# A change to a kernel

A Trainium2 kernel in Tile. Each change is traced through the code before it is run; then its result is given, and at the end why.

## The kernel

This version passes the check below.

~~~python
from contextlib import ExitStack
import concourse.bass as bass
import concourse.tile as tile
from concourse import mybir
from concourse.bass import ts
from concourse.masks import make_identity
from concourse._compat import with_exitstack
F32 = mybir.dt.float32
AF = mybir.ActivationFunctionType
ALU = mybir.AluOpType
AX = mybir.AxisListType
PSUM = bass.MemoryType.PSUM
DRAM = bass.MemoryType.DRAM
P = 128
EPS = 1e-5
GW = 512
TG = GW // P
A11, A12, A22, S1, S2, S3, S4 = range(7)
DONE = (0, 3, 2, 1)
class Pump:
    def __init__(self):
        self.jobs = []
        self.later = []
        self.rate = 1
        self.gate = None
        self.owed = 0
    def add(self, gen):
        self.jobs.append(gen)
    def defer(self, gen, gap, gap2=None, need=True):
        self.later.append([gap, gap if gap2 is None else gap2, gen, need, True])
    def mark(self):
        self.gate = self.jobs[-1] if self.jobs else None
    def pass_mark(self):
        while self.gate in self.jobs:
            self.step(1)
        self.flush(False)
    def flush(self, all=True):
        for job in list(self.later):
            if all or job[3]:
                for _ in job[2]:
                    pass
                self.later.remove(job)
    def tick(self, idle=False):
        for job in list(self.later):
            job[0] -= 0.5 if idle and job[4] else 1
            if job[0] <= 0:
                job[0], job[4] = job[1], False
                if next(job[2], "done") == "done":
                    self.later.remove(job)
    def step(self, n=1):
        self.owed += n
        n, self.owed = int(self.owed), self.owed - int(self.owed)
        while n > 0 and (self.jobs or self.later):
            try:
                idle = not self.jobs
                if not idle:
                    next(self.jobs[0])
                n -= 1
                self.tick(idle)
            except StopIteration:
                self.jobs.pop(0)
    def drain(self):
        while self.jobs:
            self.step(1)
        self.flush()
@with_exitstack
def kernel_body(
    ctx: ExitStack,
    tc: tile.TileContext,
    x: bass.AP,
    xT: bass.AP,
    slices: bass.AP,
    blocks: bass.AP,
    emb: bass.AP,
    embT: bass.AP,
    w_l0: bass.AP,
    b_l0: bass.AP,
    w_l1: bass.AP,
    w_self: bass.AP,
    w_neigh: bass.AP,
    b_l2: bass.AP,
    w_l3: bass.AP,
    b_l3: bass.AP,
    out: bass.AP,
):
    nc = tc.nc
    N = x.shape[0] * x.shape[1]
    BF = x.shape[2]
    D = emb.shape[2]
    F = b_l0.shape[1]
    B = BF // F
    NT = N // P
    NG = N // GW
    NP = B // 2
    DH = D // 2
    RING = 4
    BLK = TG * GW
    big = ctx.enter_context(tc.tile_pool(name="big", bufs=1))
    const = ctx.enter_context(tc.tile_pool(name="const", bufs=1))
    small = ctx.enter_context(tc.tile_pool(name="small", bufs=1))
    ring = ctx.enter_context(tc.tile_pool(name="ring", bufs=RING))
    ring2 = None
    sums = ctx.enter_context(tc.tile_pool(name="sums", bufs=1))
    dram = ctx.enter_context(tc.tile_pool(name="dram", bufs=1, space=DRAM))
    t1T = dram.tile([NP, P, N], F32, tag="t1T", name="t1T")
    pump = Pump()
    first = ExitStack()
    xy = big.tile([P, NT, 2, BF], F32, tag="xy", name="xy")
    comb = [dram.tile([8, P, BLK], F32, tag=f"comb{q}", name=f"comb{q}") for q in range(7)]
    def slice_chunk(ns, j, parts=1):
        a = ring.tile([P, TG, NG, P], F32, tag="a", name="a")
        for c in range(parts):
            m = ts(c, TG // parts)
            nc.sync.dma_start(a[:, m], slices[ns, j][:, m])
        return a
    chunks = {}
    chunks[0, 0] = slice_chunk(0, 0, TG)
    for t in range(TG):
        nc.scalar.dma_start(xy[:, t, 0, :], x[:, t, :])
    for j in range(1, NG):
        tq = slice(j * TG, (j + 1) * TG)
        nc.sync.dma_start(xy[:, tq, 0, :], x[:, tq, :])
        chunks[0, j] = slice_chunk(0, j)
    ident = const.tile([P, P], F32, tag="ident", name="ident")
    make_identity(nc, ident)
    W1A, W1B, W2N, W2S, W3X, W3A, W3AA = range(7)
    wd = const.tile([P, 7, P], F32, tag="wd", name="wd")
    w3o = const.tile([P, 2, F], F32, tag="w3o", name="w3o")
    w2o = const.tile([P, 2, F], F32, tag="w2o", name="w2o")
    b2 = const.tile([P, F], F32, tag="b2", name="b2")
    b3 = const.tile([P, F], F32, tag="b3", name="b3")
    def xcol(slot, t, p):
        return xy[:, t, slot, ts(p, 2 * F)]
    loads = 0
    banks = 0
    p_mm2 = None
    def load(q, s):
        nonlocal loads
        loads += 1
        pool = ring2 if ring2 is not None and loads > RING and loads % (RING + 3) > RING else ring
        a = pool.tile([P, TG, TG, P], F32, tag="a", name="a")
        if q in (A11, A12, A22) and s < 4:
            i, j = {A11: (0, 0), A12: (0, 2), A22: (2, 2)}[q]
            nc.sync.dma_start(a, blocks[i + s // 2, j + s % 2])
        else:
            nc.sync.dma_start(a, comb[q][s].rearrange("p (n m c) -> p n m c", n=TG, m=TG))
        return a
    def product(src, feature, between=None, rate=1, own=None, pin=False):
        def quarter(h, c):
            return xy[:, h * NT // 2 : (h + 1) * NT // 2, src, c * 4 * F : (c + 1) * 4 * F]
        def add(out, a, b, op=ALU.add):
            nc.vector.tensor_tensor(out, a, b, op)
            return out
        def new_t():
            return sums.tile([P, NT // 2, 4 * F], F32, tag="T", name="T", bufs=3)
        def new_c():
            return sums.tile([P, 4, GW], F32, tag="C", name="C", bufs=4)
        def inner(q, b, finish, early=None):
            b11, b12, b21, b22 = (
                b[:, hm * TG : (hm + 1) * TG, ts(hc, 2 * F)] for hm in range(2) for hc in range(2)
            )
            def new():
                return sums.tile([P, TG, 2 * F], F32, tag="t", name="t", bufs=5)
            t1 = add(new(), b12, b11, ALU.subtract)
            t2 = add(new(), b22, t1, ALU.subtract)
            t3 = add(new(), b22, b12, ALU.subtract)
            t4 = add(new(), b21, t2, ALU.subtract)
            def mul(ps, s, xb, start, stop=True):
                a = load(q, s)
                for m in range(TG):
                    nc.tensor.matmul(
                        ps, xb[:, m, :], a[:, :, m, :], start=(start and m == 0),
                        stop=(m == TG - 1), skip_group_check=True,
                    )
                pump.step(pump.rate)
            def bank(n):
                nonlocal banks
                banks += 1
                pool = p_mm if p_mm2 is None or banks % 3 else p_mm2
                return pool.tile([P, GW], F32, tag="mm", name=f"mm{n}")
            pa, pb = bank("a"), bank("b")
            mul(pa, 0, b11, True)
            p1 = sums.tile([P, GW], F32, tag="p1", name="p1")
            nc.scalar.copy(p1, pa)
            if early is not None:
                early(2, p1)
            mul(pb, 5, t2, True)
            u2 = add(sums.tile([P, GW], F32, tag="u2", name="u2"), pb, p1)
            if early is not None:
                early(1, u2)
            mul(pa, 1, b21, False)
            finish(0, pa, None)
            mul(pb, 6, t3, False)
            u3 = add(sums.tile([P, GW], F32, tag="u3", name="u3"), pb, p1)
            if early is not None:
                early(3, u3)
            pc = bank("c")
            mul(pc, 4, t1, True)
            finish(3, pc, u3)
            mul(pb, 3, t4, False)
            finish(2, pb, p1)
            mul(pc, 7, b22, False)
            finish(1, pc, u2)
        def fresh(c):
            def finish(blk, ps, plus):
                if plus is None:
                    nc.scalar.copy(c[:, blk, :], ps)
                else:
                    add(c[:, blk, :], ps, plus)
            return finish,
        def onto(c, base, give=None, then=None):
            def early(blk, plus):
                add(c[:, blk, :], base[:, blk, :], plus)
            def finish(blk, ps, plus):
                add(c[:, blk, :], ps, (base if plus is None else c)[:, blk, :])
                if give is not None:
                    hand_over(c, *give, blk)
                if then is not None:
                    then(blk)
            return finish, early
        def hand_over(c, ih, ch, blk):
            pump.add(feature(2 * ih + blk // 2, 2 * ch + blk % 2, c[:, blk, :]))
        def prior(ih, ch):
            if own is not None:
                for blk in DONE:
                    pump.add(own(2 * ih + blk // 2, 2 * ch + blk % 2))
        b11, b12, b21, b22 = (quarter(h, c) for h in range(2) for c in range(2))
        pump.pass_mark()
        u, v = new_c(), new_c()
        t1 = new_t()
        sub = nc.vector.tensor_tensor(t1, b12, b11, ALU.subtract)
        if pin:
            tc.keep_in_program_order(sub)
        inner(A11, b11, *fresh(u))
        inner(S1, t1, *fresh(v))
        pump.drain()
        pump.rate = rate
        if between is not None:
            between()
        t2 = new_t()
        sub = nc.vector.tensor_tensor(t2, b22, t1, ALU.subtract)
        if pin:
            tc.keep_in_program_order(sub)
        prior(0, 0)
        c = new_c()
        inner(A12, b21, *onto(c, u, (0, 0)))
        t3 = new_t()
        sub = nc.vector.tensor_tensor(t3, b22, b12, ALU.subtract)
        if pin:
            tc.keep_in_program_order(sub)
        t4 = add(new_t(), b21, t2, ALU.subtract)
        prior(0, 1)
        prior(1, 0)
        c = new_c()
        inner(S2, t2, *onto(u, u, then=lambda blk: add(c[:, blk], u[:, blk], v[:, blk])))
        inner(S4, b22, *onto(c, c, (0, 1)))
        pump.mark()
        prior(1, 1)
        def last(blk):
            add(v[:, blk], v[:, blk], u[:, blk])
            hand_over(v, 1, 1, blk)
        inner(S3, t3, *onto(u, u, then=last))
        inner(A22, t4, *onto(u, u, (1, 0)))
    def to_nodes(dst, pool, tiles, p, hT):
        pt = pool.tile([P, TG, P], F32, tag="pt", name="pt_n")
        for k in range(TG):
            nc.tensor.transpose(pt[:, k, :], hT[:, ts(k, P)], ident)
        nc.scalar.copy(xy[:, tiles, dst, ts(p, 2 * F)], pt)
    def layernorm(i, p0, n, slot, mean=False, store=False, pool_sq=False):
        cols = slice(p0 * 2 * F, (p0 + n) * 2 * F)
        tiles = slice(i * TG, (i + 1) * TG)
        shape = [P, TG, 2 * n, F]
        v = xy[:, tiles, slot, cols].rearrange("p t (b f) -> p t b f", f=F)
        def new(tag, shape=shape[:3], bufs=1):
            return small.tile(shape, F32, tag=f"{tag}{n}", name=tag, bufs=bufs)
        if mean:
            sm = new("sm")
            nc.vector.tensor_reduce(sm, v, AX.X, ALU.add)
            nc.vector.scalar_tensor_tensor(
                v, sm.unsqueeze(3).to_broadcast(shape), -1.0 / F, v, ALU.mult, ALU.add
            )
        if n == 1:
            sq = sums.tile([P, TG, 2, F], F32, tag="t", name="sq1", bufs=5)
        else:
            sq = small.tile([P, TG, 4, F], F32, tag="sq", name="sq")
        if pool_sq:
            nc.gpsimd.tensor_tensor(sq, v, v, ALU.mult)
        else:
            nc.scalar.activation(sq, v, AF.Square)
        yield
        ss = new("ss")
        tc.keep_in_program_order(nc.vector.tensor_reduce(ss, sq, AX.X, ALU.add))
        nc.vector.tensor_scalar(ss, ss, 1.0 / F, EPS, ALU.mult, ALU.add)
        rs = new("rs")
        nc.vector.reciprocal(rs, ss)
        nc.scalar.activation(rs, rs, AF.Sqrt)
        nw = new("nw")
        nc.vector.tensor_tensor(nw, rs, rs, ALU.mult)
        nc.vector.scalar_tensor_tensor(nw, nw, -0.5, ss, ALU.mult, ALU.mult)
        nc.vector.scalar_tensor_tensor(rs, nw, 1.5, rs, ALU.add, ALU.mult)
        nc.vector.tensor_tensor(v, v, rs.unsqueeze(3).to_broadcast(shape), ALU.mult)
        if store:
            for k in range(n):
                nc.sync.dma_start(out[:, p0 + k, tiles], xy[:, tiles, slot, ts(p0 + k, 2 * F)])
        yield
    def then(feature, slot, single=(), gap=0, after=None, **kw):
        seen = set()
        def both(i, p, hT):
            yield from feature(i, p, hT)
            seen.add((i, p))
            if (i // 2, p // 2) in single:
                yield from layernorm(i, p, 1, slot, **kw)
            elif (i, p ^ 1) in seen:
                norm = layernorm(i, p - p % 2, 2, slot, **kw)
                if gap:
                    pump.defer(norm, gap, need=i < NG // 2)
                else:
                    yield from norm
                if after is not None:
                    for k in range(2):
                        pump.defer(after(i, p - p % 2 + k), 4 + k, 2, i < NG // 2)
        return both
    if True:
        l0 = first.enter_context(tc.tile_pool(name="l0", bufs=1))
        e_sb = l0.tile([P, NT, D], F32, tag="e_sb", name="e_sb")
        nc.gpsimd.dma_start(e_sb, emb)
        wn = l0.tile([P, 3, D, F], F32, tag="wn", name="wn")
        def center(w, half=slice(0, P)):
            shape = list(w.shape)
            m = small.tile([P, shape[1]], F32, tag="wm", name="wm")[half]
            nc.vector.tensor_reduce(m, w, AX.X, ALU.add)
            nc.vector.scalar_tensor_tensor(
                w, m.unsqueeze(2).to_broadcast(shape), -1.0 / F, w, ALU.mult, ALU.add
            )
        def load_weights():
            for k in range(2):
                nc.sync.dma_start(wn[k * F : (k + 1) * F], w_l0.rearrange("n i d o -> i n d o"))
            nc.gpsimd.memset(wd, 0.0)
            w3 = l0.tile([P, 5, F], F32, tag="s", name="w3", bufs=2)
            for k in range(2):
                half = slice(k * F, (k + 1) * F)
                for i, src in ((W1A, w_l1[0]), (W1B, w_l1[1]), (W2N, w_neigh), (W2S, w_self)):
                    nc.sync.dma_start(wd[half, i, half], src)
                nc.sync.dma_start(w3[half], w_l3.rearrange("(k i) o -> i k o", i=F))
            nc.sync.dma_start(b2, b_l2.to_broadcast([P, F]))
            nc.sync.dma_start(b3, b_l3.to_broadcast([P, F]))
            return w3
        def sum_weights(w3):
            nc.vector.tensor_tensor(wn[:, 0], wn[:, 0], wn[:, 2], ALU.subtract)
            nc.vector.tensor_scalar(wn[:, 2], wn[:, 2], 2.0, None, ALU.mult)
            for k in range(2):
                half = slice(k * F, (k + 1) * F)
                nc.vector.tensor_tensor(wd[half, W3A, half], w3[half, 1], w3[half, 3], ALU.add)
                nc.vector.tensor_tensor(w3[half, 2], w3[half, 2], w3[half, 4], ALU.add)
                nc.vector.tensor_tensor(wd[half, W3X, half], w3[half, 0], w3[half, 2], ALU.subtract)
                nc.vector.tensor_scalar(wd[half, W3AA, half], w3[half, 2], 2.0, None, ALU.mult)
            for k in range(2):
                half = slice(k * F, (k + 1) * F)
                center(wd[half, W2N:, half], half)
            for w in (W2S, W3X):
                nc.vector.tensor_tensor(wd[:, w, :], wd[:, w, :], ident, ALU.add)
            center(wn.rearrange("p n d o -> p (n d) o"))
            for k in range(2):
                half = slice(k * F, (k + 1) * F)
                for n, w in enumerate((W3A, W3X)):
                    nc.vector.tensor_copy(w3o[half, n], wd[half, w, half])
                for n, w in enumerate((W2N, W2S)):
                    nc.vector.tensor_copy(w2o[half, n], wd[half, w, half])
            center(b2.unsqueeze(1))
            center(b3.unsqueeze(1))
        def prepare(ns, ch):
            ch = [c.rearrange("p m i n -> p i m n") for c in ch]
            def add(out, a, b, op=ALU.add):
                nc.vector.tensor_tensor(out, a, b, op)
            def kept(tag, shape, bufs):
                s = sums.tile([P, *shape, GW], F32, tag=tag, name="s" + ("i" if tag == "C" else "o"), bufs=bufs)
                n = "ab"[: len(shape)]
                return s, s.rearrange(f"p {' '.join(n)} (m n) -> p {' '.join(n)} m n", m=TG)
            def keep(q, s0, src):
                dst = comb[q][s0 : s0 + src.shape[1]].rearrange("s p (n c) -> p s n c", n=TG)
                nc.gpsimd.dma_start(dst[:, :, ns], src)
            def inner(q, q00, q01, q10, q11):
                flat, s = kept("C", (4,), 4)
                add(s[:, 0], q10, q11)
                add(s[:, 1], s[:, 0], q00, ALU.subtract)
                add(s[:, 2], q00, q10, ALU.subtract)
                add(s[:, 3], q01, s[:, 1], ALU.subtract)
                keep(q, 4, flat)
            def raw(I, J):
                return [ch[2 * J + b][:, 2 * I + a] for a in range(2) for b in range(2)]
            def outer(a, b, op):
                flat, s = kept("T", (2, 2), 3)
                for c in range(2):
                    add(s[:, :, c], a(c), b(c), op)
                return flat
            def rq(I, J):
                return lambda c: ch[2 * J + c][:, 2 * I : 2 * I + 2]
            def sq(s):
                return lambda c: s[:, :, c].rearrange("p a (m n) -> p a m n", m=TG)
            def put(q, s):
                flat = s.rearrange("p a b c -> p (a b) c")
                keep(q, 0, flat[:, :2])
                keep(q, 3, flat[:, 3:])
                inner(q, *(flat[:, k].rearrange("p (m n) -> p m n", m=TG) for k in range(4)))
            inner(A11, *raw(0, 0))
            inner(A12, *raw(0, 1))
            inner(A22, *raw(1, 1))
            s1 = outer(rq(1, 0), rq(1, 1), ALU.add)
            put(S1, s1)
            s2 = outer(sq(s1), rq(0, 0), ALU.subtract)
            put(S2, s2)
            s4 = outer(rq(0, 1), sq(s2), ALU.subtract)
            put(S4, s4)
            s3 = outer(rq(0, 0), rq(1, 0), ALU.subtract)
            put(S3, s3)
        with tc.tile_pool(name="p_n", bufs=4, space=PSUM) as p_n, tc.tile_pool(
            name="p_tn", bufs=2, space=PSUM
        ) as p_tn, tc.tile_pool(name="p_b", bufs=1, space=PSUM) as p_b:
            rise = p_tn.tile([P, TG, P], F32, tag="pt", name="rise")
            for k in range(8):
                nc.tensor.matmul(rise[:, k % TG, :], ident, ident, start=True, stop=True)
            bias0 = sums.tile([D, F], F32, tag="p1", name="bias0")
            nc.scalar.dma_start(bias0, b_l0)
            pb = p_b.tile([P, NT, F], F32, tag="pb", name="pb")
            eT = [l0.tile([D, GW], F32, tag="xT" if g < 2 else "tT", name="eT", bufs=2) for g in range(NG)]
            for g in range(NG):
                nc.scalar.dma_start(eT[g], embT[:, ts(g, GW)])
            def biases():
                for t in range(NT):
                    tc.keep_in_program_order(nc.tensor.matmul(
                        pb[:, t, :], eT[t // TG][:, ts(t % TG, P)], bias0, start=True, stop=True
                    ))
                    if t % TG == TG - 1:
                        yield
            for ns in range(TG):
                tiles = slice(ns, NT, TG)
                ps = [p_n.tile([P, GW], F32, tag="mm", name="ps_n") for p in range(NP)]
                ch = [chunks.pop((ns, j)) for j in range(NG)]
                prepare(ns, ch)
                if ns == 1:
                    sum_weights(w3)
                for j in range(NG):
                    steps = [(p, m) for p in range(NP) for m in range(TG)]
                    if ns == 0 and j == 0:
                        steps = [(p, m) for m in range(TG) for p in range(NP)]
                    for k, (p, m) in enumerate(steps):
                        mm = nc.tensor.matmul(
                            ps[p],
                            xcol(0, TG * j + m, p),
                            ch[j][:, m],
                            start=(j == 0 and m == 0),
                            stop=(j == NG - 1 and m == TG - 1),
                            skip_group_check=True,
                        )
                        if ns == j == k == 0:
                            tc.keep_in_program_order(mm)
                        if k % TG == TG - 1:
                            pump.step()
                    if ns == TG - 1:
                        v = xy[:, j * TG : (j + 1) * TG, 0, :].rearrange("p t (b f) -> p t b f", f=F)
                        bias = pb[:, j * TG : (j + 1) * TG, :].unsqueeze(2).to_broadcast([P, TG, B, F])
                        nc.vector.tensor_tensor(v, v, bias, ALU.add)
                        sm = small.tile([P, TG, B], F32, tag="xm", name="xm")
                        nc.vector.tensor_reduce(sm, v, AX.X, ALU.add)
                        nc.vector.scalar_tensor_tensor(
                            v, sm.unsqueeze(3).to_broadcast([P, TG, B, F]), -1.0 / F, v, ALU.mult, ALU.add
                        )
                for p in range(NP):
                    hT = sums.tile([P, GW], F32, tag=f"u{2 + p % 2}", name="hT")
                    nc.scalar.copy(hT, ps[p])
                    nc.sync.dma_start(
                        t1T[p].rearrange("f (i n c) -> f i n c", i=NG, n=TG)[:, :, ns],
                        hT.rearrange("f (i c) -> f i c", i=NG),
                    )
                    def back(p=p, hT=hT, tiles=tiles):
                        to_nodes(1, p_tn, tiles, p, hT)
                        yield
                    pump.add(back())
                if ns + 1 < TG:
                    for j in range(NG):
                        chunks[ns + 1, j] = slice_chunk(ns + 1, j)
                if ns == 0:
                    w3 = load_weights()
                    pump.add(biases())
            pump.drain()
        p_mm = ctx.enter_context(tc.tile_pool(name="p_mm", bufs=2, space=PSUM))
        if True:
            p_y = first.enter_context(tc.tile_pool(name="p_y", bufs=3, space=PSUM))
            order = [
                (2 * ih + k // 2, 2 * ch + k % 2)
                for ih, ch in ((0, 0), (0, 1), (1, 1), (1, 0)) for k in DONE
            ]
            fetched = {}
            def fetch(k):
                if k < len(order):
                    i, p = order[k]
                    fetched[i, p] = [l0.tile([P, GW], F32, tag=n, name=n, bufs=2) for n in ("xT", "tT")]
                    for tile_, src in zip(fetched[i, p], (xT, t1T)):
                        nc.sync.dma_start(tile_, src[p][:, ts(i, GW)])
            def feature0(g, p, hT):
                if (g, p) == order[0]:
                    fetch(0)
                fetch(order.index((g, p)) + 1)
                terms = fetched.pop((g, p)) + [hT]
                for k in range(TG):
                    t = g * TG + k
                    acc = xy[:, t, 0, ts(p, 2 * F)].rearrange("p (b f) -> p b f", f=F)
                    s = l0.tile([P, DH, 2, F], F32, tag="s", name="s", bufs=2)
                    for h in range(2):
                        y = p_y.tile([P, 2, DH * F], F32, tag="y", name="y")
                        for n in range(3):
                            for b in range(2):
                                half = slice(b * F, (b + 1) * F)
                                nc.tensor.matmul(
                                    y[:, b, :], terms[n][half, ts(k, P)],
                                    wn[half, n, h * DH : (h + 1) * DH, :],
                                    start=(n == 0), stop=(n == 2),
                                )
                        for d in range(DH):
                            e = e_sb[:, t, h * DH + d : h * DH + d + 1]
                            if h == 0:
                                nc.vector.scalar_tensor_tensor(
                                    acc, y[:, :, ts(d, F)], e, acc, ALU.mult, ALU.add
                                )
                            else:
                                nc.scalar.activation(s[:, d], y[:, :, ts(d, F)], AF.Copy, scale=e)
                        if h == 0:
                            yield
                    n = DH // 2
                    while n:
                        nc.gpsimd.tensor_tensor(s[:, :n], s[:, :n], s[:, n : 2 * n], ALU.add)
                        n //= 2
                    nc.gpsimd.tensor_tensor(acc, acc, s[:, 0], ALU.add)
                    yield
            product(1, then(feature0, 0, gap=4, pool_sq=True), rate=4)
    late = p_z = None
    def to_late():
        nonlocal late, p_z, p_mm2, ring2, loads
        first.close()
        late = ctx.enter_context(tc.tile_pool(name="late", bufs=1))
        ring2 = ctx.enter_context(tc.tile_pool(name="ring2", bufs=3))
        loads = 0
        p_mm2 = ctx.enter_context(tc.tile_pool(name="p_mm2", bufs=1, space=PSUM))
        p_z = ctx.enter_context(tc.tile_pool(name="p_z", bufs=5, space=PSUM))
    def pair_transposed(g, p, slot):
        pt = p_z.tile([P, GW], F32, tag="z", name="pt2")
        for k in range(TG):
            nc.tensor.transpose(pt[:, ts(k, P)], xy[:, g * TG + k, slot, ts(p, 2 * F)], ident)
        xT = late.tile([P, GW], F32, tag="xT", name="xT", bufs=2)
        nc.scalar.copy(xT, pt)
        return xT
    def project(terms):
        z = p_z.tile([P, TG, P], F32, tag="z", name="z")
        for k in range(TG):
            for n, (aT, w) in enumerate(terms):
                nc.tensor.matmul(
                    z[:, k, :], aT[:, ts(k, P)], wd[:, w, :],
                    start=(n == 0), stop=(n == len(terms) - 1),
                )
        return z
    def part(g, p, slot):
        return xy[:, g * TG : (g + 1) * TG, slot, ts(p, 2 * F)]
    def feature1a(g, p, hT):
        nc.scalar.activation(part(g, p, 1), project([(hT, W1A)]), AF.Relu)
        yield
    def feature1b(g, p, hT):
        z = project([(hT, W1B)])
        nc.vector.scalar_tensor_tensor(part(g, p, 0), z, 0.0, part(g, p, 0), ALU.max, ALU.add)
        yield
    product(0, feature1a, to_late, pin=True)
    def both_terms(src, w, b):
        def own(g, p):
            xT = pair_transposed(g, p, src)
            yield
            z = [p_z.tile([P, TG, 2, F], F32, tag="z", name="z2") for _ in range(2)]
            for k in range(TG):
                for n in range(2):
                    half = slice(n * F, (n + 1) * F)
                    nc.tensor.matmul(z[n][:, k], xT[half, ts(k, P)], w[half], start=True, stop=True)
            tiles = slice(g * TG, (g + 1) * TG)
            for n in range(2):
                cols = ts(2 * p + n, F)
                nc.scalar.copy(xy[:, tiles, 0, cols], z[n][:, :, 0])
                nc.vector.tensor_tensor(
                    xy[:, tiles, 1, cols], z[n][:, :, 1],
                    b.unsqueeze(1).to_broadcast([P, TG, F]), ALU.add,
                )
            yield
        return own
    def onto_rest(g, p, hT):
        pt = p_z.tile([P, TG, P], F32, tag="z", name="pt3")
        for k in range(TG):
            nc.tensor.transpose(pt[:, k, :], hT[:, ts(k, P)], ident)
        nc.vector.tensor_tensor(part(g, p, 1), pt, part(g, p, 1), ALU.add)
        yield
    product(1, then(feature1b, 0, mean=True, after=both_terms(0, w2o, b2)), rate=2)
    product(0, then(onto_rest, 1))
    def feature3(g, p, hT):
        nc.vector.tensor_tensor(part(g, p, 0), project([(hT, W3AA)]), part(g, p, 0), ALU.add)
        yield
    product(1, feature3, own=both_terms(1, w3o, b3), rate=2)
    product(0, then(onto_rest, 1, single=[(1, 0)], store=True), rate=2)
    pump.drain()
def kernel(
    x, adj, L0_gnn_embedding, L0_gnn_weight, L0_gnn_bias, L1_gnn_net_params,
    L2_gnn_weight_self, L2_gnn_weight_neighbor, L2_gnn_bias, L3_gnn_weight, L3_gnn_bias,
):
    import numpy as np
    import concourse.bacc as bacc
    from concourse.bass_utils import run_bass_kernel_spmd
    x = np.asarray(x)
    B, N, F = x.shape
    cut = np.asarray(adj).reshape(4, 4, 128, 4, 4, 128)
    layout = [
        ("x", x.transpose(1, 0, 2).reshape(N // 128, 128, B * F).transpose(1, 0, 2)),
        ("xT", x.transpose(0, 2, 1).reshape(B // 2, 2 * F, N)),
        ("slices", cut.transpose(1, 3, 5, 4, 0, 2)),
        ("blocks", cut.transpose(0, 3, 5, 1, 4, 2)),
        ("emb", np.asarray(L0_gnn_embedding).reshape(N // 128, 128, -1).transpose(1, 0, 2)),
        ("embT", np.asarray(L0_gnn_embedding).T),
        ("w_l0", np.asarray(L0_gnn_weight).transpose(1, 2, 0, 3)),
        ("b_l0", np.asarray(L0_gnn_bias)),
        ("w_l1", np.asarray(L1_gnn_net_params).reshape(2, F, F)),
        ("w_self", np.asarray(L2_gnn_weight_self)),
        ("w_neigh", np.asarray(L2_gnn_weight_neighbor)),
        ("b_l2", np.asarray(L2_gnn_bias).reshape(1, F)),
        ("w_l3", np.asarray(L3_gnn_weight)),
        ("b_l3", np.asarray(L3_gnn_bias).reshape(1, F)),
    ]
    nc = bacc.Bacc("TRN2", target_bir_lowering=False, num_devices=1)
    arrays, args = {}, []
    for name, a in layout:
        a = np.ascontiguousarray(a)
        arrays[f"in_{name}"] = a
        args.append(
            nc.dram_tensor(f"in_{name}", a.shape, mybir.dt.from_np(a.dtype), kind="ExternalInput").ap()
        )
    args.append(nc.dram_tensor("out", (128, B // 2, N // 128, 2 * F), F32, kind="ExternalOutput").ap())
    with tile.TileContext(nc) as tc:
        kernel_body(tc, *args)
    r = run_bass_kernel_spmd(nc, [arrays], core_ids=[0])
    o = np.asarray(r.results[0]["out"])
    return np.ascontiguousarray(
        o.reshape(128, B // 2, N // 128, 2, F).transpose(1, 3, 2, 0, 4).reshape(B, N, F)
    )
~~~

## The check

Each version is built for the chip and then run in the instruction-level simulator with its race detector on. The run must end, and the outputs must be finite and agree with the reference within bounds. A version can fail by a data race, a semaphore race, a deadlock, NaN or inf, wrong values, a read of memory that it has not written, or a refusal by the build. The simulator fills memory that was never written with NaN and refuses most reads of bytes that still belong to an earlier tile. Tile gives a tile its slot at its first write; tiles of one tag take their slots in the order in which the code first writes them, while other ready work may be reordered; a deadlock over slots is found when the kernel is built. The race detector takes semaphore waits and drains, with what follows from them, as order. Queue order serves between TensorE's matmuls and transposes, except in the row-tile case below; on another engine it does not order a compute instruction's write after an earlier compute instruction's read, whatever the distance. It also counts as data races, when nothing orders them, two engines on one PSUM bank and 32-partition quadrant, reads included; two matmuls from different row tiles of one tiling mode into one bank and quadrant; and two Pool instructions in which different Q7 cores both read or both write the same 16 partitions, the cores being counted from each operand's start partition. A wait on an engine's compute instruction covers its earlier compute instructions. Most reads of SBUF or PSUM bytes last written under another tensor's name are refused, padding included.

## Change 1, to the kernel above

~~~diff
--- before.py
+++ after.py
@@ -322,8 +322,6 @@
         return both
     if True:
         l0 = first.enter_context(tc.tile_pool(name="l0", bufs=1))
-        e_sb = l0.tile([P, NT, D], F32, tag="e_sb", name="e_sb")
-        nc.gpsimd.dma_start(e_sb, emb)
         wn = l0.tile([P, 3, D, F], F32, tag="wn", name="wn")
         def center(w, half=slice(0, P)):
             shape = list(w.shape)
@@ -336,7 +334,7 @@
             for k in range(2):
                 nc.sync.dma_start(wn[k * F : (k + 1) * F], w_l0.rearrange("n i d o -> i n d o"))
             nc.gpsimd.memset(wd, 0.0)
-            w3 = l0.tile([P, 5, F], F32, tag="s", name="w3", bufs=2)
+            w3 = sums.tile([P, 5, F], F32, tag="t", name="w3", bufs=5)
             for k in range(2):
                 half = slice(k * F, (k + 1) * F)
                 for i, src in ((W1A, w_l1[0]), (W1B, w_l1[1]), (W2N, w_neigh), (W2S, w_self)):
@@ -368,7 +366,7 @@
                     nc.vector.tensor_copy(w2o[half, n], wd[half, w, half])
             center(b2.unsqueeze(1))
             center(b3.unsqueeze(1))
-        def prepare(ns, ch):
+        def prepare(ns, ch, outers):
             ch = [c.rearrange("p m i n -> p i m n") for c in ch]
             def add(out, a, b, op=ALU.add):
                 nc.vector.tensor_tensor(out, a, b, op)
@@ -402,46 +400,86 @@
                 keep(q, 0, flat[:, :2])
                 keep(q, 3, flat[:, 3:])
                 inner(q, *(flat[:, k].rearrange("p (m n) -> p m n", m=TG) for k in range(4)))
+            outers[S1] = s1 = outer(rq(1, 0), rq(1, 1), ALU.add)
+            outers[S2] = s2 = outer(sq(s1), rq(0, 0), ALU.subtract)
             inner(A11, *raw(0, 0))
+            outers[S3] = s3 = outer(rq(0, 0), rq(1, 0), ALU.subtract)
+            yield
+            put(S1, s1)
+            yield
+            put(S2, s2)
+            outers[S4] = s4 = outer(rq(0, 1), sq(s2), ALU.subtract)
             inner(A12, *raw(0, 1))
             inner(A22, *raw(1, 1))
-            s1 = outer(rq(1, 0), rq(1, 1), ALU.add)
-            put(S1, s1)
-            s2 = outer(sq(s1), rq(0, 0), ALU.subtract)
-            put(S2, s2)
-            s4 = outer(rq(0, 1), sq(s2), ALU.subtract)
+            yield
+            put(S3, s3)
             put(S4, s4)
-            s3 = outer(rq(0, 0), rq(1, 0), ALU.subtract)
-            put(S3, s3)
+            yield
         with tc.tile_pool(name="p_n", bufs=4, space=PSUM) as p_n, tc.tile_pool(
             name="p_tn", bufs=2, space=PSUM
-        ) as p_tn, tc.tile_pool(name="p_b", bufs=1, space=PSUM) as p_b:
+        ) as p_tn, tc.tile_pool(name="p_b", bufs=1, space=PSUM) as p_b, tc.tile_pool(
+            name="xs", bufs=1
+        ) as xs:
             rise = p_tn.tile([P, TG, P], F32, tag="pt", name="rise")
             for k in range(8):
                 nc.tensor.matmul(rise[:, k % TG, :], ident, ident, start=True, stop=True)
-            bias0 = sums.tile([D, F], F32, tag="p1", name="bias0")
-            nc.scalar.dma_start(bias0, b_l0)
+            bias0 = small.tile([P, F], F32, tag="bias0", name="bias0")
+            for k in range(2):
+                nc.scalar.dma_start(bias0[k * F : k * F + D], b_l0)
             pb = p_b.tile([P, NT, F], F32, tag="pb", name="pb")
-            eT = [l0.tile([D, GW], F32, tag="xT" if g < 2 else "tT", name="eT", bufs=2) for g in range(NG)]
+            e_tile = small.tile([P, TG, 4, F], F32, tag="sq", name="eT").rearrange("p t b f -> p (t b f)")
+            eT = [e_tile[g // 2 * F : g // 2 * F + D, ts(g % 2, GW)] for g in range(NG)]
             for g in range(NG):
                 nc.scalar.dma_start(eT[g], embT[:, ts(g, GW)])
             def biases():
                 for t in range(NT):
+                    g = t // TG
                     tc.keep_in_program_order(nc.tensor.matmul(
-                        pb[:, t, :], eT[t // TG][:, ts(t % TG, P)], bias0, start=True, stop=True
+                        pb[:, t, :], eT[g][:, ts(t % TG, P)], bias0[g // 2 * F : g // 2 * F + D],
+                        start=True, stop=True,
                     ))
                     if t % TG == TG - 1:
                         yield
-            for ns in range(TG):
-                tiles = slice(ns, NT, TG)
-                ps = [p_n.tile([P, GW], F32, tag="mm", name="ps_n") for p in range(NP)]
-                ch = [chunks.pop((ns, j)) for j in range(NG)]
-                prepare(ns, ch)
-                if ns == 1:
-                    sum_weights(w3)
+            def xq(h, c):
+                v = xy[:, h * NT // 2 : (h + 1) * NT // 2, 0, c * 4 * F : (c + 1) * 4 * F]
+                return v.rearrange("p (t h) c -> p t h c", h=2)
+            T = [
+                xy[:, 2:NT:TG, 1, :].rearrange("p t (h c) -> p t h c", h=2),
+                xs.tile([P, NT // 4, 2, 4 * F], F32, tag="T2", name="T2"),
+                xy[:, 3:NT:TG, 1, :].rearrange("p t (h c) -> p t h c", h=2),
+                xs.tile([P, NT // 4, 2, 4 * F], F32, tag="T4", name="T4"),
+            ]
+            def sums_of_x():
+                sub = ALU.subtract
+                nc.vector.tensor_tensor(T[0], xq(0, 1), xq(0, 0), sub)
+                nc.vector.tensor_tensor(T[1], xq(1, 1), T[0], sub)
+                nc.vector.tensor_tensor(T[2], xq(1, 1), xq(0, 1), sub)
+                nc.vector.tensor_tensor(T[3], xq(1, 0), T[1], sub)
+            def join_bias(h, c):
+                v = xq(h, c).rearrange("p t h (b f) -> p (t h) b f", f=F)
+                bias = pb[:, h * NT // 2 : (h + 1) * NT // 2, :].unsqueeze(2)
+                nc.vector.tensor_tensor(v, v, bias.to_broadcast([P, NT // 2, B // 2, F]), ALU.add)
+            def load_chunks(ns, *js):
+                if ns < TG:
+                    for j in js:
+                        chunks[ns, j] = slice_chunk(ns, j)
+            def bank():
+                return p_n.tile([P, GW], F32, tag="mm", name="ps_n")
+            def keep_t1(ns, p, hT):
+                nc.sync.dma_start(
+                    t1T[p].rearrange("f (i n c) -> f i n c", i=NG, n=TG)[:, :, ns],
+                    hT.rearrange("f (i c) -> f i c", i=NG),
+                )
+            def new_h():
+                return sums.tile([P, GW], F32, tag="t", name="hT", bufs=5)
+            def back(ns, p, hT):
+                to_nodes(1, p_tn, slice(ns, NT, TG), p, hT)
+                yield
+            def plain_slice(ns, ch):
+                ps = [bank() for p in range(NP)]
                 for j in range(NG):
                     steps = [(p, m) for p in range(NP) for m in range(TG)]
-                    if ns == 0 and j == 0:
+                    if j == 0:
                         steps = [(p, m) for m in range(TG) for p in range(NP)]
                     for k, (p, m) in enumerate(steps):
                         mm = nc.tensor.matmul(
@@ -452,40 +490,118 @@
                             stop=(j == NG - 1 and m == TG - 1),
                             skip_group_check=True,
                         )
-                        if ns == j == k == 0:
+                        if j == k == 0:
                             tc.keep_in_program_order(mm)
-                        if k % TG == TG - 1:
-                            pump.step()
-                    if ns == TG - 1:
-                        v = xy[:, j * TG : (j + 1) * TG, 0, :].rearrange("p t (b f) -> p t b f", f=F)
-                        bias = pb[:, j * TG : (j + 1) * TG, :].unsqueeze(2).to_broadcast([P, TG, B, F])
-                        nc.vector.tensor_tensor(v, v, bias, ALU.add)
-                        sm = small.tile([P, TG, B], F32, tag="xm", name="xm")
-                        nc.vector.tensor_reduce(sm, v, AX.X, ALU.add)
-                        nc.vector.scalar_tensor_tensor(
-                            v, sm.unsqueeze(3).to_broadcast([P, TG, B, F]), -1.0 / F, v, ALU.mult, ALU.add
+                hT = [new_h() for p in range(NP)]
+                for p in range(NP):
+                    nc.scalar.copy(hT[p], ps[p])
+                return hT
+            def fast_slice(ns, ch, held):
+                outers = {}
+                parts = prepare(ns, ch, outers)
+                def raw(I, J):
+                    return lambda j, m: ch[2 * J + j][:, m, 2 * I : 2 * I + 2]
+                def summed(q):
+                    return lambda j, m: outers[q][:, :, j, ts(m, P)]
+                def x_of(h, c):
+                    return lambda k, p: xcol(0, h * NT // 2 + k, 2 * c + p)
+                def t_of(n):
+                    return lambda k, p: T[n - 1][:, k // 2, k % 2, ts(p, 2 * F)]
+                def mul(ps, a, b, start=True):
+                    for p in range(2):
+                        for k in range(NT // 2):
+                            nc.tensor.matmul(
+                                ps[:, ts(p, GW // 2)], b(k, p), a(k // TG, k % TG),
+                                start=(start and p == k == 0), stop=(k == NT // 2 - 1),
+                                skip_group_check=True,
+                            )
+                        pump.step()
+                    return ps
+                hT = {}
+                def done(blk, ps, plus):
+                    ih, c = blk // 2, blk % 2
+                    for p in range(2):
+                        if 2 * c + p not in hT:
+                            hT[2 * c + p] = new_h()
+                        nc.vector.tensor_tensor(
+                            hT[2 * c + p][:, ts(ih, GW // 2)], ps[:, ts(p, GW // 2)],
+                            plus[:, ts(p, GW // 2)], ALU.add,
                         )
-                for p in range(NP):
-                    hT = sums.tile([P, GW], F32, tag=f"u{2 + p % 2}", name="hT")
-                    nc.scalar.copy(hT, ps[p])
-                    nc.sync.dma_start(
-                        t1T[p].rearrange("f (i n c) -> f i n c", i=NG, n=TG)[:, :, ns],
-                        hT.rearrange("f (i c) -> f i c", i=NG),
-                    )
-                    def back(p=p, hT=hT, tiles=tiles):
-                        to_nodes(1, p_tn, tiles, p, hT)
-                        yield
-                    pump.add(back())
-                if ns + 1 < TG:
-                    for j in range(NG):
-                        chunks[ns + 1, j] = slice_chunk(ns + 1, j)
+                def plus(tag, a, b):
+                    u = sums.tile([P, GW], F32, tag=tag, name=tag)
+                    nc.vector.tensor_tensor(u, a, b, ALU.add)
+                    return u
+                next(parts)
+                pa = mul(bank(), raw(0, 0), x_of(0, 0))
+                p1 = sums.tile([P, GW], F32, tag="p1", name="p1")
+                nc.scalar.copy(p1, pa)
+                load_chunks(ns + 1, 0, 1)
+                next(parts)
+                p2 = mul(bank(), raw(0, 1), x_of(1, 0))
+                if ns == TG - 1:
+                    join_bias(0, 1)
+                    join_bias(0, 0)
+                pc = mul(bank(), summed(S1), t_of(1))
+                for job in held:
+                    pump.add(back(*job))
+                next(parts)
+                pb_ = mul(bank(), summed(S2), t_of(2))
+                u2 = plus("u2", pb_, p1)
+                done(0, p2, p1)
+                pd = mul(bank(), raw(1, 1), t_of(4))
+                load_chunks(ns + 1, 2, 3)
+                nc.vector.tensor_tensor(u2, pc, u2, ALU.add)
+                next(parts)
+                if ns == TG - 1:
+                    join_bias(1, 0)
+                mul(pb_, summed(S3), t_of(3), start=False)
+                u3 = plus("u3", pb_, p1)
+                done(3, pc, u3)
+                done(2, pd, u3)
+                pe = mul(bank(), summed(S4), x_of(1, 1))
+                done(1, pe, u2)
+                return [hT[p] for p in range(NP)]
+            for ns in range(TG):
+                ch = [chunks.pop((ns, j)) for j in range(NG)]
                 if ns == 0:
+                    for n, _ in enumerate(prepare(ns, ch, {})):
+                        if n == 1:
+                            sums_of_x()
+                    hT = plain_slice(ns, ch)
+                    load_chunks(1, *range(NG))
                     w3 = load_weights()
                     pump.add(biases())
+                else:
+                    if ns == 1:
+                        sum_weights(w3)
+                    hT = fast_slice(ns, ch, held)
+                for p in range(NP):
+                    keep_t1(ns, p, hT[p])
+                held = []
+                for p in range(NP):
+                    if ns == TG - 2:
+                        held.append((ns, p, hT[p]))
+                    else:
+                        pump.add(back(ns, p, hT[p]))
+            join_bias(1, 1)
             pump.drain()
+        def centered(h, c):
+            v = xy[:, h * NT // 2 : (h + 1) * NT // 2, 0, c * 4 * F : (c + 1) * 4 * F]
+            v = v.rearrange("p t (b f) -> p t b f", f=F)
+            sm = small.tile([P, NT // 2, B // 2], F32, tag="xm", name="xm")
+            nc.vector.tensor_reduce(sm, v, AX.X, ALU.add)
+            yield
+            sm = sm.unsqueeze(3).to_broadcast([P, NT // 2, B // 2, F])
+            nc.vector.scalar_tensor_tensor(v, sm, -1.0 / F, v, ALU.mult, ALU.add)
+            yield
+        for h, c in ((0, 0), (0, 1), (1, 1), (1, 0)):
+            pump.add(centered(h, c))
         p_mm = ctx.enter_context(tc.tile_pool(name="p_mm", bufs=2, space=PSUM))
         if True:
             p_y = first.enter_context(tc.tile_pool(name="p_y", bufs=3, space=PSUM))
+            l0y = first.enter_context(tc.tile_pool(name="l0y", bufs=1))
+            e_sb = l0y.tile([P, NT, D], F32, tag="e_sb", name="e_sb")
+            nc.gpsimd.dma_start(e_sb, emb)
             order = [
                 (2 * ih + k // 2, 2 * ch + k % 2)
                 for ih, ch in ((0, 0), (0, 1), (1, 1), (1, 0)) for k in DONE
@@ -494,7 +610,7 @@
             def fetch(k):
                 if k < len(order):
                     i, p = order[k]
-                    fetched[i, p] = [l0.tile([P, GW], F32, tag=n, name=n, bufs=2) for n in ("xT", "tT")]
+                    fetched[i, p] = [l0y.tile([P, GW], F32, tag=n, name=n, bufs=2) for n in ("xT", "tT")]
                     for tile_, src in zip(fetched[i, p], (xT, t1T)):
                         nc.sync.dma_start(tile_, src[p][:, ts(i, GW)])
             def feature0(g, p, hT):
@@ -505,7 +621,7 @@
                 for k in range(TG):
                     t = g * TG + k
                     acc = xy[:, t, 0, ts(p, 2 * F)].rearrange("p (b f) -> p b f", f=F)
-                    s = l0.tile([P, DH, 2, F], F32, tag="s", name="s", bufs=2)
+                    s = l0y.tile([P, DH, 2, F], F32, tag="s", name="s", bufs=2)
                     for h in range(2):
                         y = p_y.tile([P, 2, DH * F], F32, tag="y", name="y")
                         for n in range(3):
~~~

### Trace

1. Hunks in order.
- `e_sb` and its load leave `l0`.
- `w3` moves to `sums` tag `t` (5 slots).
- `prepare` becomes a generator, exports `outers`, and reorders tags `T` (3 slots) and `C` (4).
- New pool `xs`. `bias0` sits at partitions 0 and 64. `eT` becomes views of `small` tag `sq`. The bias matmuls into `pb` use two row tiles.
- `T[0]` and `T[2]` live in `xy` slot 1; `T2` and `T4` live in `xs`.
- `plain_slice` for ns=0, `fast_slice` for ns=1..3 on tag `mm` (4 banks), `hT` on tag `t`, `held`, `join_bias`.
- `centered` jobs; pool `l0y` takes `e_sb`, `xT`, `tT`, `s`.

2. Sizes. `reshape(4, 4, 128, 4, 4, 128)` gives N=2048, NT=16, NG=4. `2*F` fills 128 partitions, so F=64. Four quarters with two pairs each give NP=4, B=8, BF=512. D is not printed. The halves `y[:, b, :]` come from different row tiles, so each needs a bank: DH*F=512, D=16.

3. Do two row tiles write one bank of `pb`? `pb` is 16×64×4 = 4096 B, two banks, 256 B per t. For t=0..7, g is 0 or 1, operands start at partition 0, and the bytes are 0..2047. For t=8..15, g is 2 or 3, operands start at 64, and the bytes are 2048..4095. The Trainium skill, "PSUM — Partial Sum Buffer", forbids different row tiles only within one bank, and `g // 2` switches exactly at the bank edge. Both operands start at `g // 2 * F`. Each `eT[g]` and each `bias0` half is written by its DMA over the same D partitions that are read. PSUM use is 4+2+2 = 8 banks.

4. Accumulation in `mul`. `start=(start and p == k == 0)` sets the flag once per bank. By the same page, that matmul clears the written-bits of the whole bank on all four quadrants, since M=128. At p=1, k=0 columns 256..511 have clear bits and are overwritten; k=1..7 add. `mul(pb_, summed(S3), t_of(3), start=False)` finds every bit set and adds. Pumped transposes and bias matmuls land in `p_tn` and `pb`, so these bits survive.

5. Indices. `ch` in `fast_slice` keeps layout p m i n, because the rearrange in `prepare` rebinds a local name. `ch[2*J+j][:, m, 2*I:2*I+2]` and `outers[q][:, :, j, ts(m, P)]` are both [P,2,128], matching 256 output columns. For h=1, k=5: j=1, m=1, chunk 3, node tile 13 = 8+5. `T[n-1][:, k//2, k%2]` undoes `(t h)` with h=2.

6. Algebra. S1=A21+A22, S2=S1−A11, S3=A11−A21, S4=A12−S2. T1=B12−B11, T2=B22−T1, T3=B22−B12, T4=B21−T2.
- `done(0, p2, p1)` = A11B11+A12B21 = C11.
- `u3` = A11B11+S2T2+S3T3. `done(3, pc, u3)` adds S1T1, giving C22. `done(2, pd, u3)` adds A22T4, giving C21.
- `u2` = A11B11+S2T2+S1T1. `done(1, pe, u2)` adds S4B22, giving C12.
Block (ih,c) goes to `hT[2c+p]` columns `ts(ih, 256)`, so both halves are written before `keep_t1`. Each VectorE add has one PSUM input.

7. Is `T[0]` or `T[2]` overwritten early? `T[0]` occupies tiles 2,6,10,14 of slot 1, the target of `back(2, ·)`. These jobs are held by `if ns == TG - 2` and added at ns=3 after `pc = mul(bank(), summed(S1), t_of(1))`, the last read. `T[2]` occupies tiles 3,7,11,15, and `back(3, ·)` is added after `fast_slice` returns. `sums_of_x` is traced at ns=0, after all `x` loads and under the name `xy`.

8. Is `x` biased before its last raw read? At ns=3, quarter (0,0) is last read by `pa` and (0,1) only by `sums_of_x` and `plain_slice`; both joins follow `p2`. Quarter (1,0) is last read by `p2`, and (1,1) by `pe`, with its join after the loop. `biases` is exhausted by step 5 of the 14 pump steps at ns=1. The `centered` jobs finish at the `pump.drain()` in `product`, ahead of any `feature0`.

9. Slots of tag `t`.
- ns=0: four `hT` plus `w3` fill 5.
- ns=1: `sum_weights` frees `w3`. Eight steps precede `done(0)`: four for biases, four for `back(0, ·)`. All slots can be released.
- ns=2: `back(1, ·)` runs in steps 1–4.
- ns=3: four held, one free. The two steps of the `pb_` mul trace `back(2,0)` and `back(2,1)`, and `done(0)` needs two slots. The `pd` mul traces the other two, and `done(3)` needs two more.
No new tile waits on a later reader.

10. Other tags.
- `mm`: `pa`, `p2`, `pc`, `pb_` take four banks. `pd` reuses `pa`'s after `nc.scalar.copy(p1, pa)`. `pe` follows `done(0)`, `done(3)` and `done(2)`.
- `T`: `s1`, `s2`, `s3` fill three. `s4` is written in the third part, after `put(S1, s1)` and the `pc` mul.
- `a`: chunks 0 and 1 are read by `s1`, `s2`, `inner(A11)`, `s3` and `pa`, all before `load_chunks(ns + 1, 0, 1)`. Chunks 2 and 3 are last read by `inner(A22)` and `pd`, before `load_chunks(ns + 1, 2, 3)`.
- `sq`: `e_tile` is finished long before the first layernorm, which writes `sq` whole.

11. SBUF in bytes per partition.
- `xy` 65536, ring 32768, const 5632.
- `sums` 24576+32768+10240+6144 = 73728.
- `small` 4096+192+128+256 (`bias0`)+256+96 = 5024.
- Subtotal 182688.
First phase: `wn` 12288 + `xs` 16384 gives 211360. Second phase: `wn` + `l0y` (1024+8192+8192) gives 212384. Late phase: 4096+24576 gives 211360. The Trainium skill, "SBUF — State Buffer", gives about 208 KiB, which leaves a few hundred bytes. The peak grows only by `bias0`. `xs` closes before `l0y` opens. The body of `make_identity` is left out.

12. Removed waits. The old `pump.step()` in the ns=0 loop had an empty queue. The centring moved with its read-then-write order intact. Tiles of `l0y` that reuse the bytes of `xs` are each written by a DMA or an activation before being read.

13. Weighing. No fault follows from the printed lines. The riskiest new access is the ScalarE write of `back(2, ·)` over `T[0]`, closed by `for job in held: pump.add(back(*job))` standing after the `pc` mul. Next come the thin SBUF margin of step 11 and the extra rounding of the seven-product form. The version is expected to pass.

Verdict before the run: it passes the check (chance of passing: 80 in 100).

### Result

The version passed the check.

## Why change 1 passed

A near version failed with a data race:

~~~text
PsumBankConflict: PSUM bank conflict (core 0): PE WRITE(pb_137) and the earlier PE WRITE(pb_137) both use PSUM bank 6, partitions 0-31, and nothing orders them: the earlier instruction is PE instruction #84 and engine PE is only synchronized with PE instructions through #60. PSUM collision: two Tensor Engine matmuls from different row tiles (stationary operands at SBUF partitions 0 and 64, tiling mode 32x128) write the same PSUM bank quadrant (partitions 0-127 and 0-127) without ordering. The PE array runs different row tiles of one tiling mode concurrently; on trn2 this is NRT error 1004 (PSUM_COLLISION) at 4 or more fp32 columns per matmul and silently wrong sums at 1-2 columns.
[cut]
~~~

From that version to this one:

~~~diff
--- before.py
+++ after.py
@@ -429,5 +429,5 @@
             pb = p_b.tile([P, NT, F], F32, tag="pb", name="pb")
             e_tile = small.tile([P, TG, 4, F], F32, tag="sq", name="eT").rearrange("p t b f -> p (t b f)")
-            eT = [e_tile[g % 2 * F : g % 2 * F + D, ts(g // 2, GW)] for g in range(NG)]
+            eT = [e_tile[g // 2 * F : g // 2 * F + D, ts(g % 2, GW)] for g in range(NG)]
             for g in range(NG):
                 nc.scalar.dma_start(eT[g], embT[:, ts(g, GW)])
@@ -436,5 +436,5 @@
                     g = t // TG
                     tc.keep_in_program_order(nc.tensor.matmul(
-                        pb[:, t, :], eT[g][:, ts(t % TG, P)], bias0[g % 2 * F : g % 2 * F + D],
+                        pb[:, t, :], eT[g][:, ts(t % TG, P)], bias0[g // 2 * F : g // 2 * F + D],
                         start=True, stop=True,
                     ))
~~~

The weak point is `pb`. The change puts the bias operands at partitions 0 and 64, so the matmuls `pb[:, t, :]` come from two row tiles. The Trainium skill, "PSUM — Partial Sum Buffer", states the deciding rule: different row tiles may not write one PSUM bank at once, and software must order them. The message says the same.

`pb` holds 16 × 256 B = 4096 B, so t=0..7 fill one bank and t=8..15 the other. With `g // 2 * F` in `eT` and `bias0[g // 2 * F : g // 2 * F + D]`, g=0,1 start at partition 0 and g=2,3 at 64. Each bank has one row tile, where queue order serves.

The near version used `g % 2 * F`. There t=0..3 start at partition 0 and t=4..7 at 64, in one bank. This matches "stationary operands at SBUF partitions 0 and 64" and "PSUM bank 6", the first after the 4 + 2 banks of `p_n` and `p_tn`. The pair is likely t=4 against one of t=0..3. `tc.keep_in_program_order` stood on these matmuls and gave no wait.

The kernel before the change kept `eT` and `bias0` at partition 0, one row tile. On the chip: not run.

The trace in hindsight. Step 3 decided it: "`g // 2` switches exactly at the bank edge" is the line the near version lacked. Step 13 ranked the write over `T[0]` riskiest and left `pb` out.

Step 8 says the `centered` jobs "finish at the `pump.drain()`". Their 8 yields are taken by the first 8 of the 14 `mul` steps before that drain. The conclusion stands.

Step 2 inferred D=16 without a printed shape; "tiling mode 32x128" fits D of at most 32. The sum in step 11, 212384 B, recounts but rests on that D and omits the body of `make_identity`. The pass settles that the build fits and that the seven-product rounding stays within bounds.

To carry over. When a change moves matmul operands with a short contraction to a second start partition, list the operand start partition and the PSUM bank for every loop index, and check that no bank and quadrant is written from two row tiles of one tiling mode without a wait or an explicit drain.
